# A change to a kernel

A Trainium2 kernel in raw Bass. Each change is traced through the code before it is run; then its result is given, and at the end why.

## The inputs

From the reference program:

~~~python
kernel_name = 'mk_perceiver_d1_seqx_r4_b5f8c8'
~~~

The reference program's inputs, by name, type and shape:

~~~text
x: float32 [64, 32, 256]
ctx_768: float32 [64, 257, 192]
L0_xattn_Wq: float32 [256, 256]
L0_xattn_bq: float32 [256]
L0_xattn_Wk: float32 [192, 256]
L0_xattn_bk: float32 [256]
L0_xattn_Wv: float32 [192, 256]
L0_xattn_bv: float32 [256]
L0_xattn_Wo: float32 [256, 256]
L0_xattn_bo: float32 [256]
L0_attn_W: float32 [256, 256]
L0_attn_proj: float32 [256]
L0_attn_concat_w: float32 [256, 512]
L0_attn_concat_b: float32 [256]
L0_ffn_Wg: float32 [8, 256]
L0_ffn_W1: float32 [8, 1024, 256]
L0_ffn_b1: float32 [8, 1024]
L0_ffn_Wo: float32 [256, 512]
L0_ffn_bo: float32 [256]
~~~

## The kernel

This version passes the check below. Parts that the changes do not touch are left out, as marked.

~~~python
from contextlib import ExitStack
import numpy as np
import concourse.bass as bass
from concourse import mybir
ALU = mybir.AluOpType
ACT = mybir.ActivationFunctionType
AX = mybir.AxisListType
F32 = mybir.dt.float32
F32R = mybir.dt.float32r
F16 = mybir.dt.float16
# ... lines 11 to 16 stand in the diff
CLAMP = 10000.0
EPS = 1e-5
NEG = float(np.finfo(np.float32).min)
E, HF = 8, 512
# ... lines 21 to 36 left out
def constants():
    p = np.arange(128)
    c = np.zeros((128, C_END), np.float32)
    c[:, C_ID:C_ID + 128] = np.eye(128)
    c[:, C_GM:C_GM + 2] = (p[:, None] // 16) % 2 == np.arange(2)
    c[:, C_MN:C_MN + 64] = np.where(np.arange(64) < (p % 64)[:, None], 0.0, NEG)
    c[:, C_M01] = (p % 64) >= 2
    c[:, C_M01 + 1] = (p % 64) < 2
    c[:, C_IOTA:C_IOTA + 8] = np.arange(8)
    c[:, C_U:C_U + 128] = p[:, None] < np.arange(128)
    c[:, C_I128:C_I128 + 128] = np.arange(128)
    c[:, C_ONE:C_ONE + 128] = 1.0
    c[:, C_PE] = np.where(p % 32 < 8, p % 32, -1)
    c[:, C_TH:C_TH + 16] = 128.0 * np.arange(16)
    c[:, C_TOK:C_TOK + 16] = 128 * np.arange(16) + p[:, None]
    return c
def tile_rows():
    p = np.arange(128)
    c = np.zeros((128, 112), np.float32)
    c[:, 0:8] = np.arange(8) < (p // 16)[:, None]
    c[:, 8:48] = np.arange(40) - (p % 16)[:, None]
    c[:, 48:112] = (np.arange(8)[:, None] >= np.arange(8)).reshape(-1)
    return c
def head_order():
    j, half, hh, gl, dd = np.meshgrid(*(np.arange(n) for n in (2, 2, 2, 2, 16)), indexing="ij")
    return (half * 128 + (2 * j + gl) * 32 + hh * 16 + dd).reshape(-1)
def build(nc, d, out, vx_d, w1_d, y_d, g_d):
    ctx = ExitStack()
    with ctx:
        def sem(name):
            return ctx.enter_context(nc.semaphore(name))
        S4 = ctx.enter_context(nc.psum_tensor("scores", [128, 4, 512], F32))
        B = [S4[:, i, :] for i in range(4)]
        B += [ctx.enter_context(nc.psum_tensor(f"bank{i}", [128, 512], F32)) for i in range(4, 8)]
# ... lines 71 to 73 left out
        def put(name, shape, dt=F32):
            size = 2 if dt == F16 else 4
            for n in shape[1:]:
                size *= n
            size = -(-size // 32) * 32
            at, end = top[0]
            assert at + size <= end, (name, at + size - end)
            top[0][0] += size
            return nc.alloc_sbuf_tensor_at(name, shape, dt, offset=at)
        area(0, 27)
        cst = put("cst", [128, C_END])
        xb = put("xb", [128, NTILE, C])
        bcol = put("bcol", [128, 8])
        bcc = put("bcc", [128, 3, C])
# ... lines 88 to 105 left out
        Wo = put("Wo", [128, 2, C])
        WaR = put("WaR", [128, 2, 2, C], F32R)
        WcR = put("WcR", [128, 2, 2, 2 * C], F32R)
# ... lines 109 to 127 left out
        s_t0e = sem("s_t0e")
        s_q = sem("s_q")
        s_qe = sem("s_qe")
        s_wh = sem("s_wh")
        s_wl = sem("s_wl")
        s_cx = [sem("s_cx0"), sem("s_cx1")]
        s_hi = sem("s_hi")
        s_lo = sem("s_lo")
        s_vx = sem("s_vx")
        s_vxe = sem("s_vxe")
# ... lines 138 to 146 left out
        s_k = sem("s_k")
        s_ke = sem("s_ke")
        s_v = sem("s_v")
        s_ve = sem("s_ve")
        s_qb = sem("s_qb")
        s_s = sem("s_s")
# ... lines 153 to 170 left out
        wA = put("wA", [128, 2, 2 * C])
        wH = put("wH", [128, 2, 2 * C], F32R)
        wL = put("wL", [128, 2, 2 * C], F32R)
        Wq = put("Wq", [128, 2, C])
        base = put("base", [128, C])
# ... lines 176 to 191 stand in the diff
        Mb = put("Mb", [128, 2, 4, 16])
        rc = put("rc", [128, 2, 4])
        nm = put("nm", [128, 2, 4])
        wst.append(put("wst1", [128, 1024]))
        whl.append(put("whl1", [128, 2, 1024], F32R))
# ... lines 197 to 210 stand in the diff
                uses += [(("t", i // 16 + 1, k), s_t0e, 2 * (i // 16 + 1) + k + 1) for k in range(2)]
            if 0 <= i < 48 and i % 16 == 12:
                uses += [(("q", i // 16 + 1, m), s_qe, 2 * (i // 16 + 1) + m + 1) for m in range(2)]
        spot = {u[0]: n for n, u in enumerate(uses)}
        def held(*key):
            return B[4 + spot[key] % 3]
# ... lines 217 to 220 left out
        with nc.Block() as block:
            @block.sync
            def _(sp):
# ... lines 224 to 229 left out
                sp.dma_start(wA[:, 0, C:2 * C], d["Wv"][0:128, :]).then_inc(s_w, 16)
                sp.dma_start(wA[0:64, 1, C:2 * C], d["Wv"][128:192, :]).then_inc(s_w, 16)
                sp.dma_start(c256[:, 0, :], d["c256"][0:128, :]).then_inc(s_w, 16)
                sp.dma_start(c256[0:64, 1, :], d["c256"][128:192, :]).then_inc(s_w, 16)
                sp.dma_start(Wq[:, :, :], d["Wq"].rearrange("(k p) n -> p k n", p=128)).then_inc(s_c, 16)
                sp.dma_start(bcol[:, :], d["bcol"]).then_inc(s_c, 16)
                sp.dma_start(wA[64:128, 1, C:2 * C], d["Wv"][128:192, :]).then_inc(s_w, 16)
                sp.wait_ge(s_cx[0], 48)
                def load_ctx(j):
                    if j >= 2:
                        sp.wait_ge(s_lo, 2 * (j - 1))
                    s = s_cx[j % 2]
                    src = d["ctxT"]
                    sp.dma_start(cx[:, j % 2, 0, :, :], src[2 * j:2 * j + 2, 0:128, :].rearrange("b p n -> p b n")).then_inc(s, 16)
                    for h in range(2):
                        sp.dma_start(cx[64 * h:64 * h + 64, j % 2, 1, :, :],
# ... lines 246 to 251 left out
                sp.wait_ge(s_vxe, 2)
# ... lines 253 to 255 left out
                def load_tails(first, n, done):
                    for r in range(4):
                        sp.dma_start(Vt[32 * r:32 * r + 32, first:first + n, :, :].rearrange("p t a b -> p t (a b)"),
# ... lines 259 to 273 stand in the diff
                    c = slice(512 * h, 512 * h + 512)
                    sp.dma_start(wst[q % 2][:, c], d["W1T"][q // 2, 128 * (q % 2):128 * (q % 2) + 128, c]
                                 ).then_inc(w_d[q % 2], 16)
# ... lines 277 to 284 left out
                for j in range(3, NPAIR):
# ... lines 286 to 296 left out
                    if j in (5, 12, 20):
                        c = (5, 12, 20).index(j) + 1
                        load_tails(16 * c, 16, s_vt[c])
# ... lines 300 to 306 stand in the diff
                        sp.dma_start(WgT[:, :, :], d["WgT"].rearrange("(k p) n -> p k n", p=128)).then_inc(s_w2, 16)
                    if j == 10:
                        sp.wait_ge(s_wsd, 4)
                        sp.dma_start(wA[:, 0, :], d["cwT"][128:256].rearrange("p k n -> p (k n)")).then_inc(s_ws, 16)
# ... lines 311 to 318 left out
            def _(g):
# ... lines 320 to 324 left out
                def rstd(c):
# ... lines 326 to 329 left out
                    g.tensor_tensor(rs[:, k], mv[:, k, 1], epw[:, 0, k], ALU.add).then_inc(s_ep, 1)
# ... lines 331 to 333 left out
                def wlow(n, h):
# ... lines 335 to 337 left out
                    g.tensor_tensor(lo[:, c], wA[:, n % 2, c], hi[:, c].bitcast(F32), ALU.subtract).then_inc(s_wsd, 1)
                    g.wait_ge(s_wsd, 2 * n + h + 1)
                rstd(0)
                def split(j, n):
                    b = j % 2
                    if n == 0:
                        g.wait_ge(s_cx[b], 48 * (j // 2 + 1))
                        g.wait_ge(s_v, 2 * (j - 1))
                    if n == 2 and j < 2:
                        g.wait_ge(s_cx[b], 48)
                    if n < 2:
                        g.tensor_scalar(hA[:, b, n, :, :], cx[:, b, n, :, :], 1.0, 1.0, ALU.mult, ALU.mult
# ... lines 350 to 367 stand in the diff
                                    ).then_inc(s_qb, 1)
                def tailpart(i):
                    g.wait_ge(s_ex, 4 * i + 4)
# ... lines 371 to 376 left out
                    g.tensor_tensor(tm[:, i % 2, :, :], Vt[:, i, :, :],
                                    Pm[:, i % 2, :, NK - 1].unsqueeze(2).broadcast_to([128, 4, VH]), ALU.mult
                                    ).then_inc(s_tm, 1)
                def norm(i):
# ... lines 381 to 383 left out
                    g.tensor_tensor(Mb[:, i % 2, :, :], Os[:, i % 2, :, 0:16],
                                    rc[:, i % 2, :].unsqueeze(2).broadcast_to([128, 4, 16]), ALU.mult
                                    ).then_inc(s_m, 1)
                split(0, 2)
# ... lines 388 to 401 stand in the diff
                    if i >= 2:
                        norm(i - 2)
                    if go:
# ... lines 405 to 408 left out
                    if i % 3 == 0 and 0 <= q < 2 * E:
                        g.wait_ge(w_h, q + 1)
                        g.tensor_tensor(whl[q % 2][:, 1, :], wst[q % 2][:, :], whl[q % 2][:, 0, :].bitcast(F32),
                                        ALU.subtract).then_inc(w_l, 1)
# ... lines 413 to 420 left out
                    if 49 <= i < 49 + NTILE:
                        m = i - 49
                        g.tensor_tensor(xb[:, m, :], xb[:, m, :], base[:, :], ALU.add).then_inc(s_xbb, 1)
                        g.wait_ge(s_xbb, m + 1)
            @block.vector
            def _(v):
# ... lines 427 to 432 left out
                def xnorm(n):
                    v.scalar_tensor_tensor(xa[:, n, :], xa[:, n, :], mv[:, n, 0:1],
                                           rs[:, n:n + 1].broadcast_to([128, C]), ALU.subtract, ALU.mult
                                           ).then_inc(s_xn, 1)
                def qevac(c):
                    for m in range(2):
                        v.wait_ge(s_q, 2 * c + m + 1)
                        v.tensor_scalar(qT[:, m, 512 * c:512 * c + 512], held("q", c, m)[:, :], bcol[:, m:m + 1], 0.25,
                                        ALU.add, ALU.mult).then_inc(s_qe, 1)
                v.memset(PT[:, 0, 0, :, :], 1.0).then_inc(s_fill, 1)
                v.wait_ge(s_x[0], 16)
                stats(0, 4)
                v.wait_ge(s_mv, 4)
                v.wait_ge(s_rs, 1)
# ... lines 447 to 459 stand in the diff
                    v.wait_ge(s_base, 1)
                    v.tensor_tensor(base[:, :], held("b")[:, 0:C], bcc[:, 0, :], ALU.add).then_inc(s_basee, 1)
                def clip(i, p):
                    v.wait_ge(s_s, 2 * i + p + 1)
# ... lines 464 to 466 left out
                    v.tensor_scalar(Pm[:, i % 2, 2 * p:2 * p + 2, :], S4[:, 2 * p:2 * p + 2, 0:NK], -CLAMP, CLAMP,
# ... lines 468 to 472 left out
                def ptevac(i):
# ... lines 474 to 476 left out
                    v.tensor_copy(PT[:, i % 2, 1, :, :].rearrange("p a b -> p (a b)"), held("p", i, 1)[:, :]
                                  ).then_inc(s_pte[1], 1)
                def total(i):
# ... lines 480 to 483 left out
                    v.tensor_tensor(Os[:, i % 2, :, :].rearrange("p a b -> p (a b)"), pO[:, 0:4 * VH],
                                    tm[:, i % 2, :, :].rearrange("p a b -> p (a b)"), ALU.add).then_inc(s_oa, 1)
# ... lines 486 to 520 left out
            def _(a):
                def qchunk(c):
                    for k in range(2):
# ... lines 524 to 526 left out
                        a.activation(xnT[:, k, :], held("t", c, k)[:, :], ACT.Copy).then_inc(s_t0e, 1)
                def highs(j):
                    a.wait_ge(s_cx[j], 48)
                    for n in range(2):
                        a.activation(hA[:, j, n, :, :], cx[:, j, n, :, :], ACT.Copy).then_inc(s_hi, 1)
                a.wait_ge(s_fill, 1)
                a.activation(PT[:, 0, 1, 0, :], PT[:, 0, 0, 0, :], ACT.Copy).then_inc(s_fill, 1)
                src = d["ctxT"][0:2]
                a.dma_start(cx[:, 0, 0, :, :], src[:, 0:128, :].rearrange("b p n -> p b n")).then_inc(s_cx[0], 16)
                for h in range(2):
                    a.dma_start(cx[64 * h:64 * h + 64, 0, 1, :, :], src[:, 128:192, :].rearrange("b p n -> p b n")
                                ).then_inc(s_cx[0], 16)
                a.dma_start(wA[:, 0, 0:C], d["Wk"][0:128, :]).then_inc(s_w, 16)
                a.dma_start(wA[0:64, 1, 0:C], d["Wk"][128:192, :]).then_inc(s_w, 16)
                a.dma_start(wA[64:128, 1, 0:C], d["Wk"][128:192, :]).then_inc(s_w, 16)
                highs(0)
# ... lines 543 to 555 stand in the diff
                        a.wait_ge(s_v1, 2)
                    if i >= 4:
                        a.wait_ge(s_o, i - 3)
                    a.activation(Vs[:, i % 4, :, :, :, 0:16].rearrange("p c g s e -> p (c g) s e"),
                                 held("v", i)[:, :].rearrange("p (g s e) -> p g s e", g=16, s=2), ACT.Copy
                                 ).then_inc(s_ve, 1)
                def ptevac(i):
# ... lines 563 to 565 left out
                    a.activation(PT[:, i % 2, 0, :, :].rearrange("p a b -> p (a b)"), held("p", i, 0)[:, :], ACT.Copy
                                 ).then_inc(s_pte[0], 1)
                def exps(i, g):
# ... lines 569 to 588 stand in the diff
                    if i % 3 == 2 and 0 <= q < 2 * E:
                        a.wait_ge(w_d[q % 2], 32 * (q // 2 + 1))
                        if q >= 2:
                            a.wait_ge(w_s[q % 2], 64 * (q // 2))
                        a.activation(whl[q % 2][:, 0, :], wst[q % 2][:, :], ACT.Copy).then_inc(w_h, 1)
                    if i in (9, 11, 29):
                        n = (9, 11, 29).index(i)
                        a.wait_ge([s_w2, s_w2, s_ws][n], [48, 48, 16][n])
                        a.activation(whalves(n)[0], wA[:, n % 2, :], ACT.Copy).then_inc(s_wsh, 1)
            @block.tensor
            def _(t):
                t.wait_ge(s_fill, 1)
                def warm(n):
                    for _ in range(n):
                        t.matmul(pO[:, :], PT[:, 0, 0, 0, :], PT[:, 0, 0, :, :].rearrange("p a b -> p (a b)"),
                                 start=True, stop=True, skip_group_check=True)
                warm(6)
                def take(*key):
                    n = spot[key]
                    if n >= 3:
                        _, s, val = uses[n - 3]
                        t.wait_ge(s, val)
                    return B[4 + n % 3]
                def qturn(c):
                    for k in range(2):
                        b = take("t", c, k)
# ... lines 615 to 619 left out
                def qproj(c):
                    t.wait_ge(s_t0e, 2 * c + 2)
                    for m in range(2):
                        b = take("q", c, m)
                        for k in range(2):
# ... lines 625 to 657 stand in the diff
                def transp(i, p):
                    b = take("p", i, p)
                    t.wait_ge(s_ex, 4 * i + 2 * p + 2)
# ... lines 661 to 665 left out
                def weigh(i):
                    t.wait_ge(s_ve, i + 1)
# ... lines 668 to 670 left out
                    for p in range(2):
                        t.wait_ge(s_pte[p], i + 1)
                        for gg in range(2):
                            g = 2 * p + gg
                            for c in range(2):
                                for h in range(4):
                                    r = slice(32 * h, 32 * h + 32)
                                    mm = t.matmul(pO[r, VH * g:VH * g + VH], PT[:, i % 2, p, 2 * gg + c, r],
                                                  Vs[:, i % 4, c, 4 * (h // 2) + g, h % 2, :], start=first,
                                                  stop=(c == 1), skip_group_check=True)
                                first = False
                    mm.then_inc(s_o, 1)
                def busy(n):
                    for _ in range(n):
                        t.matmul(B[0][:, :], cst[:, C_ONE:C_ONE + 128], cst[:, 0:512], start=True, stop=True,
                                 skip_group_check=True)
                t.wait_ge(s_id, 16)
                qturn(0)
                warm(1)
                t.wait_ge(s_c, 32)
                t.wait_ge(s_w, 16 * 8)
# ... lines 692 to 698 stand in the diff
                    t.wait_ge(s_c2, 16)
                    t.wait_ge(s_w3, 16 * 2)
                    b = take("b")
                    for k in range(2):
# ... lines 703 to 712 stand in the diff
                        transp(i - 1, 0)
                    if 2 <= i < T + 2:
                        weigh(i - 2)
                    if 1 <= i < T:
                        for p in range(2):
                            transp(i - 1, p)
                    if i == T:
                        transp(i - 1, 1)
# ... lines 721 to 730 stand in the diff
                        qturn(i // 16 + 1)
                    if 0 <= i < 48 and i % 16 == 12:
                        qproj(i // 16 + 1)
# ... lines 734 to 738 left out
        yn = put("yn", [128, 4, C])
# ... lines 740 to 742 left out
        xn = put("xn", [128, 4, C])
        Yv = put("Yv", [128, 4, C])
# ... lines 745 to 832 left out
        uses = [(("y", c, h), u_x, 2 * c + h + 1) for c in range(2) for h in range(2)]
        for k in range(6):
            c = k - 1
            if 0 <= c < 4:
                uses += [(("h", c, m), u_he, 2 * c + m + 1) for m in range(2)]
            if k < 4:
                uses += [(("t", k, h), u_tl, 2 * k + h + 1) for h in range(2)]
            if 0 <= c < 4:
                uses += [(("s", c), u_l, c + 1)]
            if k + 2 < 4:
                uses += [(("y", k + 2, h), u_x, 2 * (k + 2) + h + 1) for h in range(2)]
# ... lines 844 to 865 left out
        def rank(t, c, b):
# ... lines 867 to 871 left out
            t.matmul(b[:, 0:40].rearrange("p (n e) -> p n e", e=E), O16[:, :],
                     csum[:, c, 0:E].unsqueeze(1).broadcast_to([128, 5, E]), start=True, stop=False,
                     skip_group_check=True)
# ... lines 875 to 877 left out
            t.matmul(b[:, 0:32].rearrange("p (n e) -> p n e", e=E), U16[:, :], Mk[:, k:k + 4, 0:E],
                     start=False, stop=True, skip_group_check=True).then_inc(u_r2, 1)
# ... lines 880 to 886 left out
        def positions(v, link, c, b):
            k = slice(4 * c, 4 * c + 4)
            v.wait_ge(u_r2, c + 1)
            v.tensor_tensor(pr[:, :, :, :], oh[:, :, k, :],
                            b[:, 0:32].rearrange("p (n e) -> p n e", e=E).unsqueeze(1).broadcast_to([128, 2, 4, E]),
                            ALU.mult).then_inc(u_rk, 1)
# ... lines 893 to 910 left out
        with nc.Block() as block:
# ... lines 912 to 943 left out
            def _(t):
# ... lines 945 to 947 left out
                def take(*key):
                    n = place[key]
                    if n >= 7:
                        _, s, val = uses[n - 7]
                        t.wait_ge(s, val)
                    return B[n % 7]
# ... lines 954 to 1058 left out
                def busy(n):
                    for _ in range(n):
                        t.matmul(bank("idle")[:, :], cst[:, C_ONE:C_ONE + 128], cst[:, 0:512], start=True, stop=True,
                                 skip_group_check=True)
# ... lines 1063 to 1101 left out
            def _(v):
# ... lines 1103 to 1109 left out
                def first(c):
                    for h in range(2):
                        v.wait_ge(u_y, 2 * c + h + 1)
                        j = 4 * c + 2 * h
                        v.tensor_tensor(xb[:, j:j + 2, :], bank("y", c, h)[:, :].rearrange("p (a c) -> p a c", a=2),
                                        xb[:, j:j + 2, :], ALU.add).then_inc(u_x, 1)
# ... lines 1116 to 1121 left out
                def lowered(c):
                    if c >= 2:
                        v.wait_ge(u_o, 2 * (c - 1))
                    for h in range(2):
                        v.wait_ge(u_te, 2 * c + h + 1)
                        v.tensor_tensor(xTl[:, c % 2, h, :], bank("t", c, h)[:, :], xTh[:, c % 2, h, :].bitcast(F32),
                                        ALU.subtract).then_inc(u_tl, 1)
                def normed():
                    v.wait_ge(u_r, 2)
                    for j in range(2):
                        v.tensor_scalar(xn[:, j, :], xb[:, j, :], mv[:, j, 0:1], rs[:, j:j + 1],
                                        ALU.subtract, ALU.mult).then_inc(u_xv, 1)
                def final_norm(c):
# ... lines 1135 to 1138 left out
                    for j in range(by_vector(c)):
                        n = 4 * c + j
                        v.tensor_scalar(yn[:, j, :], xb[:, n, :], mv[:, n, 0:1], rs[:, n:n + 1],
                                        ALU.subtract, ALU.mult).then_inc(f_yv, 1)
# ... lines 1143 to 1146 left out
                def kept(c):
# ... lines 1148 to 1150 left out
                    v.scalar_tensor_tensor(out=xb[:, 4 * c:4 * c + 4, :], in0=xn[:, :, :], scalar=m10,
                                           in1=xb[:, 4 * c:4 * c + 4, :], op0=ALU.mult, op1=ALU.add).then_inc(u_b2, 1)
# ... lines 1153 to 1161 left out
                def weighted(c):
# ... lines 1163 to 1167 left out
                    for h in range(2):
                        r = slice(64 * h, 64 * h + 64)
                        v.tensor_tensor(Ab[r, :, 64 * h:64 * h + 64], L[r, :, :],
                                        sm[r, 2, :].unsqueeze(2).broadcast_to([64, 4, 64]), ALU.mult).then_inc(u_a, 1)
                def third(c):
                    v.wait_ge(u_b2, c + 1)
                    for h in range(2):
                        v.wait_ge(u_z, 2 * c + h + 1)
                        j = 4 * c + 2 * h
                        v.scalar_tensor_tensor(out=xb[:, j:j + 2, :],
                                               in0=zs[:, h, :].rearrange("p (a c) -> p a c", a=2), scalar=m01,
                                               in1=xb[:, j:j + 2, :], op0=ALU.mult, op1=ALU.add).then_inc(u_x3, 1)
# ... lines 1180 to 1196 left out
                def chosen(c):
# ... lines 1198 to 1203 left out
                    v.tensor_tensor(Mk[:, k, 0:E], oh[:, 0, k, :], oh[:, 1, k, :], ALU.add).then_inc(u_mk, 1)
# ... lines 1205 to 1208 left out
                    if c < 3:
                        link(v.tensor_reduce(ms[:, :], Mk[:, k, 0:E].rearrange("p n e -> p e n"), AX.X, ALU.add))
                        v.tensor_tensor(csum[:, c + 1, 0:E], csum[:, c, 0:E], ms[:, :], ALU.add).then_inc(u_cs, 1)
# ... lines 1212 to 1250 left out
            def _(g):
                g.wait_ge(s_ote, T)
                g.memset(Ab[:, :, :], 0.0).then_inc(u_az, 1)
                def scales(n, c, moments, step, done):
                    k = slice(4 * c, 4 * c + 4)
                    g.wait_ge(moments, 4 * c + 4)
                    g.tensor_tensor(rs[:, k], mv[:, k, 1], epw[:, 0, k], ALU.add).then_inc(step, 1)
                    g.wait_ge(step, 3 * c + 1)
                    g.tensor_tensor(rs[:, k], rs[:, k], epw[:, 1, k], ALU.pow).then_inc(step, 1)
                    g.tensor_scalar(nb[:, n, k], mv[:, k, 0], -1.0, 1.0, ALU.mult, ALU.mult).then_inc(step, 1)
                    g.wait_ge(step, 3 * c + 3)
                    g.tensor_tensor(nb[:, n, k], nb[:, n, k], rs[:, k], ALU.mult).then_inc(done, 1)
                def biased(c):
                    for h in range(2):
                        g.wait_ge(u_ye, 2 * c + h + 1)
                        g.tensor_tensor(Yv[:, 2 * h:2 * h + 2, :], Yv[:, 2 * h:2 * h + 2, :],
                                        bcc[:, 1, :].unsqueeze(1).broadcast_to([128, 2, C]), ALU.add).then_inc(u_yb, 1)
# ... lines 1268 to 1277 left out
            def _(a):
# ... lines 1279 to 1303 left out
                def highs(c):
                    if c >= 2:
                        a.wait_ge(u_o, 2 * (c - 1))
                    for h in range(2):
                        a.wait_ge(u_t, 2 * c + h + 1)
                        a.activation(xTh[:, c % 2, h, :], bank("t", c, h)[:, :], ACT.Copy).then_inc(u_te, 1)
# ... lines 1310 to 1329 left out
                def gate_out(c):
# ... lines 1331 to 1333 left out
                    a.activation(gc[:, :], bank("g", c)[:, 0:128], ACT.Copy).then_inc(f_gc, 1)
# ... lines 1335 to 1340 left out
                def gate_in(c):
                    for h in range(2 - (c == 3)):
# ... lines 1343 to 1345 left out
                        a.activation(gh[:, h, :], bank("t3", c, h)[:, :], ACT.Copy).then_inc(f_hi, 1)
# ... lines 1347 to 1420 left out
        with nc.Block() as block:
# ... lines 1422 to 1457 left out
            def glu(v, i):
# ... lines 1459 to 1474 left out
                v.tensor_tensor(gg[:, i % 2, :], gg[:, i % 2, :], sg[:, i % 2, :], ALU.mult).then_inc(e_g, 1)
            def final(v, j):
# ... lines 1477 to 1479 left out
                v.tensor_tensor(fo[:, j % 4, :], B[4 + j % 4][:, 0:C], xb[:, j, :], ALU.add).then_inc(c_f, 1)
            @block.vector
            def _(v):
# ... lines 1483 to 1487 left out
                v.tensor_tensor(gs[:, 1, :], g8[:, :, 1], g8[:, :, 0], ALU.subtract).then_inc(f_gs, 1)
                v.tensor_tensor(gl[:, :, :], gl[:, :, :], g8[:, :, 0].unsqueeze(2).broadcast_to([128, NTILE, E]),
                                ALU.subtract).then_inc(f_gs, 1)
# ... lines 1491 to 1503 left out
                v.tensor_copy(inv[:, :], B[1][:, 0:40]).then_inc(r_iv, 1)
# ... lines 1505 to 1511 left out
                v.tensor_scalar(ew[:, 0, :], tf[0:1, :], 4096.0, None, ALU.mult).then_inc(r_ew, 1)
                v.tensor_scalar(ew[:, 1, :], tf[0:1, :], 1024.0, None, ALU.mult).then_inc(r_ew, 1)
# ... lines 1514 to 1534 left out
                for i in range(NS):
# ... lines 1536 to 1543 left out
                    if i >= 2 and i - 2 < NTILE:
                        n = i - 2
                        v.scalar_tensor_tensor(out=xb[:, n, :], in0=bcc[:, 2, :], scalar=gs[:, 0, n:n + 1],
                                               in1=xb[:, n, :], op0=ALU.mult, op1=ALU.add).then_inc(r_b3, 1)
                glu(v, NS - 1)
                v.wait_ge(r_b3, NTILE)
                for j in range(NTILE):
# ... lines 1551 to 1553 left out
                    v.tensor_scalar(zc[:, j % 2, :], cg[:, j % 4, 0, :], cmb[:, 0, j:j + 1], None, ALU.mult
                                    ).then_inc(c_m, 1)
                    v.wait_ge(c_m, j + 1)
                    v.scalar_tensor_tensor(out=zc[:, j % 2, :], in0=cg[:, j % 4, 1, :], scalar=cmb[:, 1, j:j + 1],
                                           in1=zc[:, j % 2, :], op0=ALU.mult, op1=ALU.add).then_inc(c_z, 1)
# ... lines 1559 to 1563 left out
            def _(a):
                def high(i):
# ... lines 1566 to 1568 left out
                    a.activation(xh[:, i % 2, :, :].rearrange("p k n -> p (k n)"), tb(i)[:, 0:C], ACT.Copy
# ... lines 1570 to 1579 left out
                for j in range(NTILE):
# ... lines 1581 to 1583 left out
                    a.activation(zT[:, j % 2, :], B[j % 2][:, :], ACT.Copy).then_inc(c_te, 1)
            @block.tensor
            def _(t):
                rank(t, 3, B[0])
                def busy(n, width=512):
                    for _ in range(n):
                        t.matmul(B[6][:, 0:width], cst[:, C_ONE:C_ONE + 128], cst[:, 0:width], start=True, stop=True,
                                 skip_group_check=True)
# ... lines 1592 to 1594 left out
                t.matmul(B[1][:, 0:40], iT[:, :], sel[:, :], start=True, stop=True).then_inc(r_i, 1)
# ... lines 1596 to 1624 left out
                def back(j):
# ... lines 1626 to 1628 left out
                    for m in range(4):
                        mm = t.transpose(B[j % 2][:, 128 * m:128 * m + 128], zc[:, j % 2, 128 * m:128 * m + 128], ident)
# ... lines 1631 to 1633 left out
                for _ in range(12):
                    t.matmul(B[2][:, :], cst[:, C_ONE:C_ONE + 128], cst[:, 0:512], start=True, stop=True,
                             skip_group_check=True)
                t.wait_ge(e_g, NS)
                back(0)
                for j in range(NTILE):
# ... lines 1640 to 1644 left out
                    for m in range(4):
                        mm = t.matmul(B[4 + j % 4][:, 0:C], zT[:, j % 2, 128 * m:128 * m + 128], WoT[:, m, :],
# ... lines 1647 to 1650 left out
def kernel(**inputs):
# ... lines 1652 to 1654 left out
    a = {k: np.asarray(v) for k, v in inputs.items()}
    ctx = a["ctx_768"]
    order = head_order()
    col = lambda v: v.reshape(-1, 128).T
    arrays = {
        "x": a["x"],
        "cst": constants(),
        "Wq": a["L0_xattn_Wq"],
        "Wk": a["L0_xattn_Wk"],
# ... lines 1664 to 1670 stand in the diff
        "brow": np.stack([a["L0_xattn_bo"], a["L0_attn_concat_b"], a["L0_ffn_bo"]]),
        "aW": a["L0_attn_W"],
        "cwT": a["L0_attn_concat_w"].T.reshape(2, 256, 256).transpose(1, 0, 2),
        "WgT": np.pad(a["L0_ffn_Wg"].T, ((0, 0), (0, 32 - E))),
# ... lines 1675 to 1678 left out
    arrays = {k: np.ascontiguousarray(v) for k, v in arrays.items()}
    d = {k: nc.dram_tensor("in_" + k, v.shape, F32, kind="ExternalInput").ap() for k, v in arrays.items()}
    out = nc.dram_tensor("out", [T, NQ, C], F32, kind="ExternalOutput").ap()
    vx_d = nc.dram_tensor("vx_d", [T, 16 * VH], F32, kind="Internal").ap()
    w1_d = nc.dram_tensor("w1_d", [E, 128, 2, 2, 1024], F32, kind="Internal").ap()
    y_d = nc.dram_tensor("y_d", [NT, C], F32, kind="Internal").ap()
# ... lines 1685 to 1688 left out
~~~

## The check

Each version is built for the chip and then run in the instruction-level simulator with its race detector on. The run must end, and the outputs must be finite and agree with the reference within bounds. A version can fail by a data race, a semaphore race, a deadlock, NaN or inf, wrong values, a read of memory that it has not written, or a refusal by the build. The simulator fills memory that was never written with NaN and refuses most reads of bytes that still belong to an earlier tile. The race detector takes semaphore waits and drains, with what follows from them, as order. Queue order serves between TensorE's matmuls and transposes, except in the row-tile case below; on another engine it does not order a compute instruction's write after an earlier compute instruction's read, whatever the distance. It also counts as data races, when nothing orders them, two engines on one PSUM bank and 32-partition quadrant, reads included; two matmuls from different row tiles of one tiling mode into one bank and quadrant; and two Pool instructions in which different Q7 cores both read or both write the same 16 partitions, the cores being counted from each operand's start partition. A wait on an engine's compute instruction covers its earlier compute instructions. Most reads of SBUF or PSUM bytes last written under another tensor's name are refused, padding included.

## Change 1, to the kernel above

~~~diff
--- before.py
+++ after.py
@@ -11,6 +11,7 @@
 I32 = mybir.dt.int32
 T, NQ, C, CK, NK = 64, 32, 256, 192, 257
 NKP = 258
+NB = 256
 VH = 17
 NT = T * NQ
 NTILE = NT // 128
@@ -176,16 +177,17 @@
         c256 = put("c256", [128, 2, T])
         PT = put("PT", [128, 2, 2, 4, 128])
         Pm = put("Pm", [128, 2, 4, NK])
-        kT = put("kT", [128, 2, 2, NKP])
         QF = put("QF", [128, 2, 2, 2 * NQ])
         Vs = put("Vs", [128, 4, 2, 8, 2, VH])
         vx = put("vx", [T, 2, 2, 4, VH])
         wst = [put("wst0", [128, 1024])]
         whl = [put("whl0", [128, 2, 1024], F32R)]
         area(139, 207.75)
-        cx = put("cx", [128, 2, 2, 2, NKP])
-        hA = put("hA", [128, 2, 2, 2, NKP], F32R)
-        lA = put("lA", [128, 2, 2, NKP], F32R)
+        cx = put("cx", [128, 2, 2, 2, NB])
+        hA = put("hA", [128, 2, 2, 2, NB], F32R)
+        lA = put("lA", [128, 2, 2, 2, NB], F32R)
+        kT = put("kT", [128, 2, 2, 2, NKP])
+        kL = put("kL", [128, 2, T])
         Vt = put("Vt", [128, T, 4, VH])
         tm = put("tm", [128, 2, 4, VH])
         Os = put("Os", [128, 2, 4, VH])
@@ -197,14 +199,16 @@
         xa = xb
         gm = cst[:, C_GM:C_GM + 2]
         pO = B[7]
-        uses = [(("t", 0, k), s_t0e, k + 1) for k in range(2)] + [(("x",), s_vxe, 2)] + [(("q", 0, m), s_qe, m + 1) for m in range(2)]
-        for i in range(-1, T + 1):
+        uses = [(("t", 0, k), s_t0e, k + 1) for k in range(2)] + [(("x",), s_vxe, 4)] + [(("q", 0, m), s_qe, m + 1) for m in range(2)]
+        uses += [(("k", 0, m), s_ke, m + 1) for m in range(2)]
+        for i in range(T + 1):
+            if i == 0:
+                uses += [(("v", b), s_ve, b + 1) for b in range(2)]
             if 1 <= i:
                 uses += [(("p", i - 1, p), s_pte[p], i) for p in range(2)]
-            if i + 1 < T:
-                uses += [(("k", i + 1, p), s_ke, 2 * (i + 1) + p + 1) for p in range(2)]
-            if i + 1 < T:
-                uses += [(("v", i + 1), s_ve, i + 2)]
+            if i + 2 < T:
+                uses += [(("k", i // 2 + 1, i % 2), s_ke, i + 3)]
+                uses += [(("v", i + 2), s_ve, i + 3)]
             if i == 0:
                 uses += [(("b",), s_basee, 1)]
             if 0 <= i < 48 and i % 16 == 11:
@@ -259,15 +263,15 @@
                                      bass.AP(tensor=vx_d.tensor, offset=first * 16 * VH + r * 4 * VH,
                                              ap=[[0, 32], [16 * VH, n], [1, 4 * VH]])).then_inc(done, 16)
                 def pace(j, n):
-                    i = 2 * j - 5 + n // 4
+                    i = 2 * j - 6 + n // 4
                     if n % 4 == 0:
                         sp.wait_ge(s_s, 2 * i + 2)
                     if n % 4 == 1:
                         sp.wait_ge(s_t, 2 * i)
                     if n % 4 == 2:
-                        sp.wait_ge(s_k, 2 * i + 4)
+                        sp.wait_ge(s_k, i + 3)
                     if n % 4 == 3:
-                        sp.wait_ge(s_v, i + 2)
+                        sp.wait_ge(s_v, i + 3)
                 def load_piece(q, h):
                     if q >= 2:
                         sp.wait_ge(w_l, q - 1)
@@ -300,7 +304,8 @@
                     if j in (7, 15):
                         load_x((7, 15).index(j) + 2)
                     if j == 3:
-                        sp.wait_ge(s_wl, 1)
+                        sp.wait_ge(s_wl, 2)
+                        sp.wait_ge(s_wh, 2)
                         sp.dma_start(wA[:, 0, :].rearrange("p (k n) -> p k n", k=2),
                                      d["aW"].rearrange("(k p) n -> p k n", p=128)).then_inc(s_w2, 16)
                         sp.dma_start(wA[:, 1, :], d["cwT"][0:128].rearrange("p k n -> p (k n)")).then_inc(s_w2, 16)
@@ -350,18 +355,23 @@
                                         ).then_inc(s_hi, 1)
                     elif n == 2:
                         g.wait_ge(s_hi, 2 * j + 2)
-                        g.tensor_tensor(lA[:, b, :, :], cx[:, b, 0, :, :], hA[:, b, 0, :, :].bitcast(F32), ALU.subtract
+                        g.tensor_tensor(lA[:, b, 0, :, :], cx[:, b, 0, :, :], hA[:, b, 0, :, :].bitcast(F32), ALU.subtract
                                         ).then_inc(s_lo, 1)
                     else:
                         g.wait_ge(s_lo, 2 * j + 1)
-                        g.tensor_tensor(hA[64:128, b, 1, :, :], cx[64:128, b, 1, :, :],
-                                        hA[64:128, b, 1, :, :].bitcast(F32), ALU.subtract).then_inc(s_lo, 1)
+                        g.tensor_tensor(lA[:, b, 1, :, :], cx[:, b, 1, :, :], hA[:, b, 1, :, :].bitcast(F32), ALU.subtract
+                                        ).then_inc(s_lo, 1)
                         g.wait_ge(s_lo, 2 * j + 2)
                 def spread(i):
                     if i % 16 == 0:
                         g.wait_ge(s_qe, 2 * (i // 16) + 2)
                     if i >= 2:
                         g.wait_ge(s_s, 2 * (i - 1))
+                    if i % 2 == 0:
+                        if i == 0:
+                            g.wait_ge(s_vxe, 4)
+                        g.tensor_scalar(kT[:, (i // 2) % 2, :, :, NK - 1], kL[:, :, i:i + 2], 1.0, 1.0, ALU.mult, ALU.mult
+                                        ).then_inc(s_qb, 1)
                     g.tensor_tensor(QF[:, i % 2, :, :].rearrange("p m (h q) -> p m h q", h=2),
                                     qT[:, :, NQ * i:NQ * i + NQ].unsqueeze(2).broadcast_to([128, 2, 2, NQ]),
                                     gm.unsqueeze(1).unsqueeze(3).broadcast_to([128, 2, 2, NQ]), ALU.mult
@@ -388,14 +398,14 @@
                 split(0, 3)
                 split(1, 2)
                 spread(0)
-                g.wait_ge(s_qb, 1)
+                g.wait_ge(s_qb, 2)
                 split(1, 3)
                 for i in range(T + 2):
                     if i + 1 < T:
                         spread(i + 1)
                     if 1 <= i <= T:
                         tailpart(i - 1)
-                    j, n = (i + 3) // 2 if i % 2 else (i + 2) // 2, 0 if i % 2 else 2
+                    j, n = (i + 3) // 2 if i % 2 else (i + 4) // 2, 2 if i % 2 else 0
                     go = 2 <= j < NPAIR
                     if go:
                         split(j, n)
@@ -447,13 +457,18 @@
                 for n in range(4):
                     xnorm(n)
                 v.wait_ge(s_wh, 1)
-                v.tensor_tensor(wL[:, :, :], wA[:, :, :], wH[:, :, :].bitcast(F32), ALU.subtract).then_inc(s_wl, 1)
+                v.tensor_tensor(wL[:, 0, :], wA[:, 0, :], wH[:, 0, :].bitcast(F32), ALU.subtract).then_inc(s_wl, 1)
+                v.tensor_tensor(wL[64:128, 1, :], wA[64:128, 1, :], wH[64:128, 1, :].bitcast(F32), ALU.subtract
+                                ).then_inc(s_wl, 1)
                 v.wait_ge(s_vx, 1)
                 v.wait_ge(s_v1, 1)
                 for h in range(2):
                     v.tensor_copy(vx[:, h, :, :, 0:16],
                                   held("x")[0:T, 128 * h:128 * h + 128].rearrange("p (g s c) -> p s g c", g=4, s=2)
                                   ).then_inc(s_vxe, 1)
+                for m in range(2):
+                    v.tensor_scalar(kL[:, m, :], held("x")[:, C + T * m:C + T * m + T], bcol[:, 2 + m:3 + m], None, ALU.add
+                                    ).then_inc(s_vxe, 1)
                 qevac(0)
                 def base_row():
                     v.wait_ge(s_c2, 16)
@@ -543,13 +558,14 @@
                 qchunk(0)
                 a.wait_ge(s_w, 16 * 8)
                 a.activation(wH[:, :, :], wA[:, :, :], ACT.Copy).then_inc(s_wh, 1)
+                a.activation(wL[0:64, 1, :], wA[0:64, 1, :], ACT.Copy).then_inc(s_wh, 1)
                 highs(1)
-                def kevac(i, m):
-                    a.wait_ge(s_k, 2 * i + m + 1)
-                    if i >= 2:
-                        a.wait_ge(s_s, 2 * (i - 1))
-                    a.activation(kT[:, i % 2, m, :], held("k", i, m)[:, 0:NKP], ACT.Identity, bias=bcol[:, 2 + m:3 + m]
-                                 ).then_inc(s_ke, 1)
+                def kevac(j, m):
+                    a.wait_ge(s_k, 2 * j + m + 1)
+                    if j >= 2:
+                        a.wait_ge(s_s, 4 * (j - 1))
+                    a.activation(kT[:, j % 2, m, :, 0:NB], held("k", j, m)[:, :].rearrange("p (b n) -> p b n", b=2),
+                                 ACT.Identity, bias=bcol[:, 2 + m:3 + m]).then_inc(s_ke, 1)
                 def vevac(i):
                     a.wait_ge(s_v, i + 1)
                     if i == 0:
@@ -569,20 +585,25 @@
                     a.wait_ge(s_nm, 2 * i + g // 2 + 1)
                     a.activation(Pm[:, i % 2, g, :], Pm[:, i % 2, g, :], ACT.Exp, bias=nm[:, i % 2, g:g + 1]
                                  ).then_inc(s_ex, 1)
-                for i in range(-1, T + 1):
+                kevac(0, 0)
+                kevac(0, 1)
+                for i in range(T + 1):
                     if 1 <= i:
                         ptevac(i - 1)
-                    if 0 <= i < T:
+                    if i == 0:
+                        vevac(0)
+                    if i < T:
                         exps(i, 0)
                         exps(i, 1)
-                    if i + 1 < T:
-                        kevac(i + 1, 0)
-                        kevac(i + 1, 1)
-                    if 0 <= i < T:
+                    if i == 0:
+                        vevac(1)
+                    if i + 2 < T:
+                        kevac(i // 2 + 1, i % 2)
+                    if i < T:
                         exps(i, 2)
                         exps(i, 3)
-                    if i + 1 < T:
-                        vevac(i + 1)
+                    if i + 2 < T:
+                        vevac(i + 2)
                     if 0 <= i < 48 and i % 16 == 11:
                         qchunk(i // 16 + 1)
                     q = (i - 8) // 3
@@ -625,33 +646,38 @@
                             mm = t.matmul(b[:, :], Wq[:, k, 128 * m:128 * m + 128], xnT[:, k, :],
                                           start=(k == 0), stop=(k == 1))
                         mm.then_inc(s_q, 1)
-                def terms(b, bi):
-                    hi0, hi1 = hA[:, b, 0, bi, :], hA[:, b, 1, bi, :]
-                    lo0 = lA[:, b, bi, :]
-                    return [(hi0, wH[:, 0, :]), (hi0, wL[:, 0, :]), (lo0, wH[:, 0, :]),
-                            (hi1, wH[:, 1, :]), (hi1, wL[:, 1, :])]
-                def kproj(i, m):
-                    b = take("k", i, m)
-                    t.wait_ge(s_lo, 2 * (i // 2 + 1))
-                    for e, (c, w) in enumerate(terms((i // 2) % 2, i % 2)):
-                        mm = t.matmul(b[:, 0:NKP], w[:, 128 * m:128 * m + 128], c, start=(e == 0), stop=(e == 4))
-                    mm.then_inc(s_k, 1)
+                def terms(x, w):
+                    return [(x(hA, 0), w(wH, 0)), (x(hA, 0), w(wL, 0)), (x(lA, 0), w(wH, 0)), (x(hA, 1), w(wL, 1))]
+                def kproj(j, m):
+                    b = take("k", j, m)
+                    t.wait_ge(s_lo, 2 * (j + 1))
+                    for e, (c, w) in enumerate(terms(lambda a, n: a[:, j % 2, n, :, :].rearrange("p b n -> p (b n)"),
+                                                     lambda a, n: a[:, n, 128 * m:128 * m + 128])):
+                        t.matmul(b[:, :], w, c, start=(e == 0), stop=False, skip_group_check=True)
+                    t.matmul(b[:, :], wH[0:64, 1, 128 * m:128 * m + 128],
+                             lA[0:64, j % 2, 1, :, :].rearrange("p b n -> p (b n)"), start=False, stop=True,
+                             skip_group_check=True).then_inc(s_k, 1)
                 def vproj(i):
                     b = take("v", i)
+                    j = (i // 2) % 2
                     for c in range(2):
-                        for e, (x, w) in enumerate(terms((i // 2) % 2, i % 2)):
-                            mm = t.matmul(b[:, C * c:C * c + C], x[:, 128 * c:128 * c + 128], w[:, C:2 * C],
-                                          start=(e == 0), stop=(e == 4))
+                        t.matmul(b[:, C * c:C * c + C], lA[64:128, j, 1, i % 2, 128 * c:128 * c + 128],
+                                 wH[64:128, 1, C:2 * C], start=True, stop=False, skip_group_check=True)
+                    for c in range(2):
+                        for e, (x, w) in enumerate(terms(lambda a, n: a[:, j, n, i % 2, 128 * c:128 * c + 128],
+                                                         lambda a, n: a[:, n, C:2 * C])):
+                            mm = t.matmul(b[:, C * c:C * c + C], x, w, start=False, stop=(e == 3), skip_group_check=True)
                     mm.then_inc(s_v, 1)
                 def scores(i):
-                    t.wait_ge(s_qb, i + 1)
-                    t.wait_ge(s_ke, 2 * i + 2)
+                    t.wait_ge(s_qb, i + 1 + i // 2 + 1)
+                    if i % 2 == 0:
+                        t.wait_ge(s_ke, i + 2)
                     if i:
                         t.wait_ge(s_cl, 2 * i)
                     for g in range(4):
                         r = slice(32 * g, 32 * g + 32)
                         for m in range(2):
-                            mm = t.matmul(B[g][64 * m:64 * m + 64, 0:NKP], QF[r, i % 2, m, :], kT[r, i % 2, m, :],
+                            mm = t.matmul(B[g][64 * m:64 * m + 64, 0:NKP], QF[r, i % 2, m, :], kT[r, (i // 2) % 2, m, i % 2, :],
                                           start=True, stop=True, skip_group_check=True)
                         if g % 2:
                             mm.then_inc(s_s, 1)
@@ -692,7 +718,13 @@
                 b = take("x")
                 for k in range(2):
                     K = 128 - 64 * k
-                    mm = t.matmul(b[0:T, 0:C], c256[0:K, k, :], wA[0:K, k, C:2 * C], start=(k == 0), stop=(k == 1))
+                    t.matmul(b[0:T, 0:C], c256[0:K, k, :], wA[0:K, k, C:2 * C], start=(k == 0), stop=(k == 1),
+                             skip_group_check=True)
+                for m in range(2):
+                    for k in range(2):
+                        K = 128 - 64 * k
+                        mm = t.matmul(b[:, C + T * m:C + T * m + T], wA[0:K, k, 128 * m:128 * m + 128], c256[0:K, k, :],
+                                      start=(k == 0), stop=(k == 1), skip_group_check=True)
                 mm.then_inc(s_vx, 1)
                 qproj(0)
                 def base_row():
@@ -703,10 +735,16 @@
                         mm = t.matmul(b[:, 0:C], bcol[:, 4 + k:5 + k].broadcast_to([128, 128]), Wo[:, k, :],
                                       start=(k == 0), stop=(k == 1))
                     mm.then_inc(s_base, 1)
-                t.wait_ge(s_wl, 1)
-                for i in range(-1, T + 2):
-                    if 0 <= i < T:
+                t.wait_ge(s_wl, 2)
+                t.wait_ge(s_wh, 2)
+                kproj(0, 0)
+                kproj(0, 1)
+                for i in range(T + 2):
+                    if i < T:
                         scores(i)
+                    if i == 0:
+                        vproj(0)
+                        vproj(1)
                     if i == T:
                         t.wait_ge(s_cl, 2 * T)
                         busy(1)
@@ -721,10 +759,9 @@
                         busy(1)
                     if i == T + 1:
                         busy(2)
-                    if i + 1 < T:
-                        for p in range(2):
-                            kproj(i + 1, p)
-                        vproj(i + 1)
+                    if i + 2 < T:
+                        kproj(i // 2 + 1, i % 2)
+                        vproj(i + 2)
                     if i == 0:
                         base_row()
                     if 0 <= i < 48 and i % 16 == 11:
@@ -1664,7 +1701,7 @@
         "Wv": a["L0_xattn_Wv"],
         "xWo": a["L0_xattn_Wo"][order],
         "c2": tile_rows(),
-        "ctxT": np.concatenate([ctx, ctx[:, -1:]], axis=1).transpose(0, 2, 1),
+        "ctxT": ctx[:, 0:NB].transpose(0, 2, 1),
         "c256": ctx[:, NK - 1, :].T,
         "bcol": np.concatenate([col(a["L0_xattn_bq"]), col(a["L0_xattn_bk"]), col(a["L0_xattn_bv"][order]),
                                 col(a["L0_attn_proj"])], axis=1),
~~~

### Trace

1. The diff, hunk by hunk.
 - NB=256 is added; NKP stays 258.
 - kT leaves its area and becomes [128,2,2,2,258]. cx, hA and lA become 256 wide, lA gains an index, and kL [128,2,64] is new.
 - `uses` (banks 4..6) is reordered: k per pair, v two ahead, x value 4.
 - `pace` offsets change. The aW load waits for s_wl 2 and s_wh 2.
 - `split` writes lA[:, b, 1]. `spread` copies kL into kT column NK-1 and adds to s_qb.
 - The Pool split schedule changes. DVE wL becomes two writes, and the kL evacuation adds to s_vxe.
 - ACT writes wL[0:64, 1], and kevac runs per pair.
 - PE: kproj, vproj, scores, the x matmuls and the loop change.
 - Host: ctxT is cut to 256 columns.

2. Does area (139, 207.75), 70400 bytes, hold? cx 8192, hA 8192, lA 8192, kT 8256, kL 512, Vt 17408, tm 544, Os 544, Mb 512, rc 32, nm 32, wst1 4096, whl1 8192. The sum is 64704, which leaves 5696 bytes. The other area loses kT. It fits.

3. Does the bank rotation match PE order? `uses` reads t0, t1, x, q0, q1, k00, k01, v0, v1, k10, v2, b. PE issues x, q(0,0), q(0,1), kproj(0,0), kproj(0,1), scores(0), vproj(0), vproj(1), kproj(1,0), vproj(2), base_row: the same order. k00 (n=5) waits s_vxe 4, and DVE adds 2 for vx and 2 for kL. v0 (n=7) waits s_qe 2, v1 waits s_ke 1, k10 waits s_ke 2, v2 waits s_ve 1. ACT runs kevac(0,0), kevac(0,1), vevac(0), so each is met. At a middle trip, i=10, the entries are k(6,0) with s_ke 13 and v12 with s_ve 13. kevac(6,0) is the 13th increment. The last, i=61, gives k(31,1) with s_ke 64 and v63 with s_ve 64. The counts agree.

4. Can scores and the Pool queue block each other? scores(i) waits s_qb at i+1+i//2+1. For i=0 that is 2, for i=1 it is 3, for i=2 it is 5. spread gives 2 on an even trip and 1 on an odd one: totals 2, 3, 5. The last, i=63, needs 64+32=96, the total. spread(0) waits s_vxe 4 and s_qe 2, both DVE work that needs nothing from scores. No cycle appears.

5. Are kT buffers reused too early? kevac(j, m) waits s_s 4(j-1), so scores(2j-3) is done, the last reader of pair j-2. For j=2 this is s_s 4, scores(0) and scores(1). The column write at spread(4) waits s_s 6, past scores(2). The column and the columns 0:256 are disjoint bytes. scores(2j) waits s_ke 2j+2, both halves. Closed.

6. Are hA and lA safe? split(j, 0) waits s_v 2(j-1), so vproj(2j-3) is done. At PE trip 2j-5, kproj(j-2, 1) stands before vproj(2j-3), so both readers are covered. split(j, 0) runs at Pool trip 2j-4 and split(j, 2) at 2j-3, before kproj(j, 0) at trip 2j-2 waits s_lo 2(j+1). cx is refilled after s_lo 2(j-1), the lows of pair j-2. No overlap is left open.

7. Do the wA and wL accesses hold? ACT writes wL[0:64, 1], DVE writes wL[:, 0] and wL[64:128, 1]: disjoint. PE waits s_wl 2 and s_wh 2, and so does the DMA over wA. The x matmuls that read wA are covered as well, since sp waits s_vxe 2, which follows s_vx 1. The algebra also holds: rows 0-63 of wL give hi·hi and rows 64-127 give hi·lo, with lA·wH added separately.

8. Do the accumulation groups in vproj keep their sums? The first loop issues, for c=0 and then c=1, `start=True, stop=False` into columns 0:256 and 256:512 of one bank, across all 128 output partitions. The Trainium skill's PSUM page states that a first_mm matmul clears the written bits of the whole 2 KiB bank on the quadrants it writes. After c=1's start, the bits of columns 0:256 are clear while their data stays. The next matmul onto c=0 has `start=False`; it finds the bit clear and overwrites. The term lA[64:128]·wH[64:128] is lost for context tokens 0..127, on every i. Columns 256:512 keep theirs. This is a low-order term of 64 of 192 input rows, so V is off by roughly the float32r rounding of those inputs. Whether that crosses the bound, or flips an expert choice, the printed lines do not settle. It is a real fault of value, of small size.

9. kproj opens one group at e=0 over the full bank, and the last matmul closes it; nothing interleaves. The x bank opens each group only after the previous one is finished, and clearing bits does not clear data. These are sound.

10. Who writes every byte of kT that scores reads? The read is `kT[r, (i // 2) % 2, m, i % 2, :]`, 258 columns, into `B[g][..., 0:NKP]`. The writes are `kT[:, j % 2, m, :, 0:NB]`, columns 0..255, and `kT[..., NK - 1]`, column 256. Column 257 has no writer in the new code. The old kevac wrote kT through `held("k", i, m)[:, 0:NKP]`, all 258 columns, with ctxT's repeated last token supplying the last one; both are removed. Could an omitted line fill it? No changed line does, and the old code needed none. kT also moved and was reshaped, with no memset added.

11. Does the unwritten column matter when clip reads only `0:NK`? The result in PSUM column 257 is not used by clip, so it need not reach an output. The matmul operand itself, however, covers never-written bytes, which the simulator holds as NaN. The check names a read of memory that was not written as a failure of its own. scores(0) performs it, at column 257 of kT[r, 0, m, 0], on every schedule.

12. Weighing. The kT read is certain and comes at scores(0), before vproj(0) in PE order; the lost low term in vproj follows and would show only in the final comparison. Slots, semaphores and space closed. The forecast is a stop at the read of kT's unwritten last column; should that be tolerated, the vproj overwrite threatens the values.

Verdict before the run: it reads memory that it has not written, or goes out of bounds (chance of passing: 10 in 100).

### Result

The version read memory that it had not written, or went out of bounds.

~~~text
RuntimeError: Attempt to read data for sbuf tensor kT_90 (id: 47) accessed memory that's partially uninitialized
~~~

## Trying a fix

Steps 10 and 11 found the stop: `kT_90` is "partially uninitialized" because `scores` asks for 258 columns (`NKP`) while the writers supply 257. Narrowing `scores` to `NK` suffices. The same patch cures step 8's cleared bits: only c=0 should start the bank in `vproj`.

~~~diff
--- before.py
+++ after.py
@@ -663,5 +663,5 @@
                     for c in range(2):
                         t.matmul(b[:, C * c:C * c + C], lA[64:128, j, 1, i % 2, 128 * c:128 * c + 128],
-                                 wH[64:128, 1, C:2 * C], start=True, stop=False, skip_group_check=True)
+                                 wH[64:128, 1, C:2 * C], start=(c == 0), stop=False, skip_group_check=True)
                     for c in range(2):
                         for e, (x, w) in enumerate(terms(lambda a, n: a[:, j, n, i % 2, 128 * c:128 * c + 128],
@@ -678,5 +678,5 @@
                         r = slice(32 * g, 32 * g + 32)
                         for m in range(2):
-                            mm = t.matmul(B[g][64 * m:64 * m + 64, 0:NKP], QF[r, i % 2, m, :], kT[r, (i // 2) % 2, m, i % 2, :],
+                            mm = t.matmul(B[g][64 * m:64 * m + 64, 0:NK], QF[r, i % 2, m, :], kT[r, (i // 2) % 2, m, i % 2, 0:NK],
                                           start=True, stop=True, skip_group_check=True)
                         if g % 2:
~~~

Each score matmul now reads columns 0 to 256, all written before its waits pass, and `clip` takes only `0:NK`. An odd width of F32 columns already occurs with `VH` = 17. In `vproj`, c=0 clears the whole bank, so c=1 overwrites its own half and both sums survive. No count or space changes. What remains is a fault in left-out lines or a late value difference; a pass is likely. Chance of passing: 83 in 100.

The patched version passed the check.

The run confirms that no unwritten byte of `kT` is read and that the outputs are within bounds. The patched version was not run on a chip. It cures the fault and gives up nothing of the change. The `vproj` hunk was not tested alone, so its need is not proven by the run; it rests on step 8's rule. Another place to mend the read is `spread`, which could write columns `NK - 1` and `NK` both.

## Why change 1 failed

The deciding rule, no read of unwritten memory, comes from the stated check and the message. Before the change, `kevac` wrote `kT[:, i % 2, m, :]` in full, its last column projected from the repeated token in `ctxT`.

A chip would likely give right values for the scores: the Trainium skill's TensorE page describes moving columns streamed one by one, so the padding column affects only its own output column, which `clip` never reads. To this read only the checker objects (not run on a chip); by step 8's rule a chip would still lose the low-order term in `vproj`.

The trace in hindsight. The forecast of a failed read was right. Steps 10 and 11 decided it, and both hold; step 11 rightly separated the unused result from the unwritten operand.

The result settles step 10's question whether a left-out line fills the column: none had. Step 8's second fault, the two `start=True` matmuls in one bank in `vproj`, is mended in the patched version as well.

To carry over. When a change replaces one full-width write of a padded buffer by narrower writes, compare the written columns with every reader's slice, the padding column included, even if its result is discarded.
